# A change to a kernel

A Trainium2 kernel in raw Bass. Each change is traced through the code before it is run; then its result is given, and at the end why.

## The inputs

From the reference program:

~~~python
kernel_name = 'mk_gnn_resnorm_d4_gnn_r16_f676d5'
~~~

The reference program's inputs, by name, type and shape:

~~~text
x: float32 [6250, 16]
src: int32 [200000]
dst: int32 [200000]
edge_attr_16: float32 [200000, 16]
edge_weight: float32 [200000]
edge_weight1: float32 [200000, 1]
L1_gnn_W_msg: float32 [16, 256]
L1_gnn_b_msg: float32 [256]
L1_gnn_W_attn: float32 [16, 256]
L1_gnn_b_attn: float32 [256]
L2_gnn_W: float32 [16, 16]
L2_gnn_b: float32 [16]
L3_gnn_eps1: float32 []
L3_gnn_w1a: float32 [16, 16]
L3_gnn_b1a: float32 [16]
L3_gnn_w1b: float32 [16, 16]
L3_gnn_b1b: float32 [16]
L3_gnn_eps2: float32 []
L3_gnn_w2a: float32 [16, 16]
L3_gnn_b2a: float32 [16]
L3_gnn_w2b: float32 [16, 16]
L3_gnn_b2b: float32 [16]
~~~

## The kernel

This version passes the check below. Parts that the changes do not touch are left out, as marked.

~~~python
import concourse.bass as bass
from concourse import mybir
from contextlib import ExitStack
# ... lines 4 to 10 stand in the diff
NB = -(-(N + 1) // P)
# ... lines 12 to 17 stand in the diff
OOB = float(1 << 20)
POISON = 1e30
TINY = 1e-30
EPS = 1e-5
DC = 7
Q = 7
QW = Q * D
DW = DC * D
NCH = NB // DC
PB = 4
F = D + 1
FROM = (0, 6, 10)
NEW = (0, 6, 12, D)
# ... lines 31 to 37 stand in the diff
BF = mybir.dt.bfloat16
HF = mybir.dt.float16
I32 = mybir.dt.int32
# ... lines 41 to 43 left out
def gnn_program(nc, x, src_in, dst_in, ew_in, ew1_in, ef_in, att_w, ident, dense_w, biases, eps, out):
    es = ExitStack()
    def sb(name, shape, dt=FP):
        return es.enter_context(nc.sbuf_tensor(name, shape, dt))
    def sem(name):
        return es.enter_context(nc.semaphore(name))
    def ring(name):
        return [sem(f"{name}_{i}") for i in range(2)]
    def dram(name, shape):
        return nc.dram_tensor(name, shape, FP).ap()
    with es:
# ... lines 55 to 57 left out
        top_tab = dram("top_tab", (P * AG, DD))
        quot_tab = nc.dram_tensor("quot_tab", (K, P), HF).ap()
        src = nc.dram_tensor("src_sorted", (P, K), I32).ap()
        dst = nc.dram_tensor("dst_sorted", (P + 2, K), I32).ap()
        ew, ew1, ef = dram("ew_sorted", (P, K)), dram("ew1_sorted", (P, K)), dram("ef_sorted", (P, K * F))
        place_tab = dram("place_tab", (NN, 1))
        idm = sb("idm", [P, P])
        ones = sb("ones", [P, P])
        edgei = sb("edgei", [P, 3], I32)
# ... lines 67 to 86 stand in the diff
        place = sb("place", [P, NB])
        below = sb("below", [P, NB])
        lower = sb("lower", [P, P])
        loweri = sb("loweri", [P, P], I32)
        key = sb("key", [P, 2], I32)
        rec = sb("rec", [P, 2 + F])
# ... lines 93 to 100 stand in the diff
        mring = sb("mring", [P, 2, U])
        pring = sb("pring", [P, 2], I32)
        parts = sb("parts", [P, NB, 3, D], BF)
        amask = sb("amask", [P, R, Q])
# ... lines 105 to 108 left out
        aidx = sb("aidx", [P, 2, G], I32)
# ... lines 110 to 115 left out
        dbuf = sb("dbuf", [P, 2, G + 1, DD])
        wide_buf = sb("wide_buf", [P, (G + 1) * 2 * DD + 2 * G * DD])
        bbuf = wide_buf[:, 0:(G + 1) * 2 * DD].rearrange("p (g t c) -> p g t c", t=2, c=DD)
# ... lines 119 to 124 stand in the diff
        slices = amax[:].rearrange("p a g c -> p (a g c)")[:, 0:2 * K].rearrange("p (a k) -> p a k", a=2).bitcast(I32)
        dsti = slices[:, 0, :]
        dstf = wide_buf[:, 0:K + 2]
        srci = slices[:, 1, :]
        raw = dbuf[:].rearrange("p a g c -> p (a g c)")
        quot = raw[:, 0:R * P].bitcast(HF)[:, 0:2 * R * P].rearrange("p (a e) -> p a e", a=2)
        picked = raw[:, R * P:R * P + R * QW].rearrange("p (r q c) -> p r q c", q=Q, c=D)
        quotT = raw[:, 0:(K // DW) * P // 2].bitcast(HF).rearrange("p (c q) -> p c q", q=P)
        flat = st[:].rearrange("p a g c -> p (a g c)")
        hot = [t[:, 0:Q * R * P // 2].bitcast(BF).rearrange("p (m e) -> p m e", m=Q)
               for t in (wide_buf, flat)]
# ... lines 136 to 142 stand in the diff
                 + [z[:].rearrange("p a g c -> p (a g c)")[:, 0:SW]]]
        x0 = sb("x0", [P, NB, D])
        xa = sb("xa", [P, NB, D])
        xb = sb("xb", [P, NB, D])
        got = sb("got", [P, NB, D])
        nt = sb("nt", [P, NB, D])
# ... lines 149 to 155 stand in the diff
        st1 = sb("st1", [P, NB])
        st2 = sb("st2", [P, NB])
# ... lines 158 to 163 stand in the diff
        s_copy = sem("s_copy")
        s_part = sem("s_part")
        s_total = sem("s_total")
# ... lines 167 to 185 left out
        s_iota = sem("s_iota")
        s_chain = sem("s_chain")
        s_loop = sem("s_loop")
        s_diag = sem("s_diag")
        s_rows = sem("s_rows")
        s_pidx = ring("s_pidx")
# ... lines 192 to 197 stand in the diff
        s_tail = sem("s_tail")
        s_turn = sem("s_turn")
        s_car = sem("s_car")
        s_back = sem("s_back")
        s_lead = sem("s_lead")
        s_att = [sem(f"s_att{i}") for i in range(NCH)]
# ... lines 204 to 208 left out
        s_dcp = sem("s_dcp")
        s_dmm = sem("s_dmm")
        s_asked = sem("s_asked")
# ... lines 212 to 218 stand in the diff
        a_got = ring("a_got")
        a_z = ring("a_z")
        a_tr = ring("a_tr")
# ... lines 222 to 230 left out
        HALF = NG // 2
        AHALF = AG // 2
        block = es.enter_context(nc.Block())
        @block.sync
        def _(sp):
# ... lines 236 to 263 stand in the diff
                sp.wait_ge(q["hot"][0], done + 1)
                load_quot(2, 0)
                with sp.Fori(0, HALF - 2) as j:
                    round_(j, True, True)
                round_(HALF - 2, True, False)
                round_(HALF - 1, False, False)
# ... lines 270 to 273 left out
            def attention_moves(features):
                states = [table.rearrange("(p k) c -> p k c", p=P) for table in state_tab]
                tops = top_tab.rearrange("(p g) c -> p (g c)", p=P)
                def load(g, s):
                    sp.dma_start(aidx[:, s, :], src[:, bass.ds(g * G, G)]).then_inc(a_idx[s], 16)
                    sp.dma_start(efs[:, s, :], features[:, bass.ds(g * (G * F), G * F)]).then_inc(a_ef[s], 16)
                def load_after(j, s):
                    sp.wait_ge(a_z[s], j)
                    sp.sem_inc(s_sp, 1)
                    load(2 * j + s, s)
                def put_states(j, s):
                    sp.wait_ge(a_st[s], j + 1)
                    sp.sem_inc(s_sp, 1)
                    for t in range(2):
                        sp.dma_start(states[t][:, bass.ds((2 * j + s) * G, G), :],
                                     st[:, s, :, t * DD:(t + 1) * DD]).then_inc(a_put[s], 16)
                def put_top(j, s):
                    sp.wait_ge(a_d[s], j + 1)
                    sp.sem_inc(s_sp, 1)
                    sp.dma_start(tops[:, bass.ds((2 * j + s) * DD, DD)], smax[:, 0, :]).then_inc(a_top, 16)
                def round_(j, more):
                    for s in range(2):
                        if more:
                            load_after(j + 2, s)
                        put_states(j, s)
                        put_top(j + s, 1 - s)
# ... lines 300 to 310 left out
            def sort():
                with sp.Fori(1, P + 1) as r:
                    sp.dma_start(srci, dst_in[bass.ds(r, 1), :].rearrange("a k -> (a k)").partition_broadcast(P)).then_inc(q_row, 16)
                    sp.wait_ge(q_rowu, r)
                    sp.sem_inc(s_sp, 1)
                sp.wait_ge(q_place, 2)
                sp.dma_start(place_tab.rearrange("(p b) c -> p (b c)", p=P), place[:]).then_inc(q_placed, 16)
                with sp.Fori(0, K) as k:
# ... lines 319 to 325 left out
                    sp.sem_inc(q_load, 1)
                    sp.wait_ge(q_done, k + 1)
                    sp.sem_inc(s_sp, 1)
            for dest, source in ((src, src_in), (ew, ew_in), (dst, dst_in), (ew1, ew1_in)):
# ... lines 330 to 354 left out
        def _(pool):
            def rows_at(ap):
                return bass.IndirectOffsetOnAxis(ap=ap, axis=0)
            def gather(dest, table, idx):
                return pool.indirect_dma_start(dest, None, table, rows_at(idx))
            def scatter(table, idx, source, **kw):
                return pool.indirect_dma_start(table, rows_at(idx), source, None, **kw)
# ... lines 362 to 383 stand in the diff
                    pool.wait_ge(q["put"][s], 16 * (done + HALF))
                fixes = 2 * n if n == 0 else 2 * n + 5
                gather(lead[:], run_tab[n], fidx[:, 0:1]).then_inc(s_fixed, 16)
                pool.wait_ge(s_lead, n + (1 if n == 0 else 2))
                scatter(run_tab[n], fidx[:, 0:1], lead2[:]).then_inc(s_fixed, 16)
                pool.wait_ge(s_fixed, 16 * (fixes + 2))
                for b in range(NB):
                    gather(got[:, b, :], run_tab[n], endi[:, b:b + 1]).then_inc(s_node[n], 16)
            def attention():
                def fetch(j, s, first):
                    pool.wait_ge(a_idx[s], 16 * (j + 1))
                    if not first:
                        pool.wait_ge(a_z[s], j)
                    pool.sem_inc(s_pool, 1)
                    for k in range(G):
                        gather(hsrc[:, s, k, :], feat[1], aidx[:, s, k:k + 1]).then_inc(a_got[s], 16)
                for s in range(2):
                    fetch(0, s, True)
                with pool.Fori(1, AHALF) as j:
# ... lines 403 to 406 left out
                pool.wait_ge(a_top, 16 * AG)
                pool.wait_ge(s_tail, 2)
                for t in range(2):
                    gather(st[:, 0, 0, t * DD:(t + 1) * DD], state_tab[t], fidx[:, 0:1]).then_inc(s_fixed, 16)
                gather(smax[:, 0, :], top_tab, fidx[:, 1:2]).then_inc(s_fixed, 16)
                pool.wait_ge(s_lead, 2)
                for t in range(2):
                    scatter(state_tab[t], fidx[:, 0:1], st[:, 0, 1, t * DD:(t + 1) * DD]).then_inc(s_fixed, 16)
                pool.wait_ge(s_fixed, 16 * 7)
                for c in range(NCH):
                    if c >= len(nodes):
                        pool.wait_ge(s_attu, c - len(nodes) + 1)
                        pool.sem_inc(s_pool, 1)
                    for b in range(DC):
                        for t in range(2):
                            gather(nodes[c % len(nodes)][:, b, t, :], state_tab[t],
                                   endi[:, c * DC + b:c * DC + b + 1]).then_inc(s_att[c], 16)
            def one(table):
                return table.rearrange("p (k c) -> (p k) c", c=1)
            def sort():
                pool.iota(loweri[:], [[1, P]], base=0, channel_multiplier=-1).then_inc(q_place, 1)
                pool.wait_ge(q_placed, 16)
                with pool.Fori(0, K) as k:
                    pool.wait_ge(q_load, k + 1)
                    pool.sem_inc(s_pool, 1)
                    gather(got_place[:], place_tab, key[:, 0:1]).then_inc(q_got, 16)
                    pool.wait_ge(q_spot, k + 1)
                    pool.sem_inc(s_pool, 1)
                    scatter(one(src), spot[:, 0:1], key[:, 1:2]).then_inc(q_put[0], 16)
                    scatter(one(dst), spot[:, 1:2], key[:, 0:1]).then_inc(q_put[0], 16)
                    scatter(one(ew), spot[:, 0:1], rec[:, 0:1]).then_inc(q_put[1], 16)
                    scatter(one(ew1), spot[:, 0:1], rec[:, 1:2]).then_inc(q_put[1], 16)
                    scatter(ef.rearrange("p (k c) -> (p k) c", c=F), spot[:, 0:1], rec[:, 2:2 + F]).then_inc(q_put[2], 16)
                    scatter(place_tab, spot[:, 2:3], tcol[:, 3:4], bounds_check=NN - 1, oob_is_err=False).then_inc(q_put[2], 16)
                    for i in range(3):
                        pool.wait_ge(q_put[i], k * 32 + 32)
                        pool.sem_inc(s_pool, 1)
                    pool.sem_inc(q_done, 1)
# ... lines 445 to 453 stand in the diff
            pool.wait_ge(s_flag, 1)
            unsorted = pool.value_load(flag[0:1, 0:1], min_val=0, max_val=P * K)
            with pool.If(unsorted > 0):
# ... lines 457 to 465 left out
        def _(act):
# ... lines 467 to 471 left out
            def dense(i):
                act.wait_ge(s_dtr, i + 1)
                nc.scalar.activation(vT[0:DW, 0:PB, :], ps[0:DW, 0, 0:PB * P].rearrange("p (c q) -> p c q", q=P), ACT.Copy)
                nc.scalar.activation(vT[0:DW, PB:NCH, :], ps[0:DW, 1, 0:(NCH - PB) * P].rearrange("p (c q) -> p c q", q=P),
                                     ACT.Copy).then_inc(s_dcp, 1)
            def load_lists(src, dst, signal):
# ... lines 478 to 480 left out
                act.dma_start(srci, src).then_inc(signal, 16)
# ... lines 482 to 491 left out
            with act.If(unsorted > 0):
                act.wait_ge(q_done, K)
                load_lists(src, dst, q_again)
            act.end_ifs()
            act.wait_ge(s_quot, 3)
            act.dma_start(quot_tab.rearrange("(c r) q -> r c q", r=DW), quotT[0:DW]).then_inc(s_quots, 16)
            act.wait_ge(s_zero, 2)
            for i in range(5):
                for c in range(DC):
                    act.dma_start(bd[c * D:(c + 1) * D, i, c * D:(c + 1) * D], dense_w[i]).then_inc(s_w, 16)
            for i in range(D):
                c = sum(i >= start for start in NEW[1:3])
# ... lines 504 to 515 stand in the diff
                    dest[:, s, lo:hi, :].rearrange("p g (i o) -> p g i o", o=D),
                    ps[:, lo:hi, :].rearrange("p g (i t o) -> p g i t o", t=2, o=D)[:, :, :, which, :], ACT.Copy)
            def products(j, s, first):
                for k in range(G):
                    act.wait_ge(a_tr[s], j * G + k + 1)
                    nc.scalar.activation(zT[0:CW, (s * G + k) % 2, :], ps[0:CW, G, 0:3 * P], ACT.Copy).then_inc(a_trs[s], 1)
# ... lines 522 to 524 left out
                    if k == HG + 1 and not first:
# ... lines 526 to 539 left out
            with act.Fori(1, AHALF - 1) as j:
# ... lines 541 to 547 left out
            for c in range(NCH):
                acted[0] += 1
                act.wait_ge(s_asked, acted[0])
                nc.scalar.activation(dbuf[:, c % 2, 0:DC, :], nodes[c % len(nodes)][:, :, 0, :], ACT.Ln).then_inc(s_ln, 1)
# ... lines 552 to 561 stand in the diff
        @block.tensor
        def _(pe):
            def carry(i, tails):
                pe.wait_ge(s_tail, 1 + i)
                for c, tail in enumerate(tails):
                    w = tail.shape[1]
                    last = nc.tensor.transpose(ps[0:w, c // PB, (c % PB) * P:(c % PB + 1) * P], tail, idm[:])
                last.then_inc(s_turn, 1)
                pe.wait_ge(s_car, 1 + i)
                for c, tail in enumerate(tails):
                    w = tail.shape[1]
                    source = cT[:, c, :] if w == P else carryT[:]
                    last = nc.tensor.transpose(ps[:, 2 + c // PB, (c % PB) * P:(c % PB) * P + w], source, idm[0:w, 0:w])
                last.then_inc(s_back, 1)
            def dense(i, w, v):
                pe.wait_ge(s_din, i + 1)
                for c in range(NCH):
                    last = nc.tensor.transpose(ps[0:DW, c // PB, (c % PB) * P:(c % PB + 1) * P],
                                               v[:, c * DC:(c + 1) * DC, :].rearrange("p b c -> p (b c)"), idm[:])
                last.then_inc(s_dtr, 1)
                pe.wait_ge(s_dcp, i + 1)
                for c in range(NCH):
                    last = nc.tensor.matmul(ps[:, 2 + c // PB, (c % PB) * DW:(c % PB + 1) * DW], vT[0:DW, c, :], bd[0:DW, w, :],
                                            start=True, stop=True)
                last.then_inc(s_dmm, 1)
            def narrow_pass(n):
                q, done = narrow, n * HALF
                pe.wait_ge(s_parts, n + 1)
                def fetch(j, s, first):
# ... lines 591 to 604 stand in the diff
                with pe.Fori(1 if n == 0 else 0, HALF) as j:
                    for s in range(2):
                        fetch(j, s, False)
# ... lines 608 to 610 left out
            nc.tensor.matmul(ps[:, 5, 0:1], ones[:], fcol[:, 4:5], start=True, stop=True).then_inc(s_total, 1)
            pe.wait_ge(s_flag, 1)
            unsorted = pe.value_load(flag[0:1, 0:1], min_val=0, max_val=P * K)
            with pe.If(unsorted > 0):
                with pe.Fori(0, K) as k:
                    pe.wait_ge(q_diag, k + 1)
                    nc.tensor.matmul(ps[:, 5, 0:P], ones[:], diag[:, 0, :], start=True, stop=True).then_inc(q_all, 1)
            pe.end_ifs()
            pe.wait_ge(s_quot, 1)
            for c in range(K // DW):
                last = nc.tensor.transpose(ps[0:DW, c // PB, (c % PB) * P:(c % PB + 1) * P], quotf[:, c * DW:(c + 1) * DW], idm[:])
            last.then_inc(s_quot, 1)
            pe.wait_ge(s_diag, 1)
            nc.tensor.matmul(ps[:, 4, 0:3 * P], ones[:], diag[:].rearrange("p a q -> p (a q)"), start=True, stop=True).then_inc(s_rows, 1)
            tail = [run[:, 1, U - 1, :]]
            narrow_pass(0)
            carry(0, tail)
            pe.wait_ge(s_w, 16 * (5 * DC + D))
            def turn(j, s, k):
                for c in range(3):
                    last = nc.tensor.transpose(ps[0:CW, G, c * P:(c + 1) * P], z[:, s, k, FROM[c] * F:FROM[c] * F + CW], idm[:])
                last.then_inc(a_tr[s], 1)
            def group(j, s, old):
# ... lines 634 to 637 left out
                for k in range(G):
# ... lines 639 to 643 left out
                    for c in range(3):
                        w = (NEW[c + 1] - NEW[c]) * 2 * D
                        last = nc.tensor.matmul(ps[:, k, NEW[c] * 2 * D:NEW[c] * 2 * D + w],
                                                zT[0:CW, (s * G + k) % 2, c * P:(c + 1) * P], wsb[0:CW, c, 0:w], start=True, stop=True)
                    if k in (HG - 1, G - 1):
                        last.then_inc(a_mm[s], 1)
# ... lines 650 to 668 left out
        def _(dve):
# ... lines 670 to 672 left out
            def link(ins):
                chained[0] += 1
                ins.then_inc(s_chain, 1)
                dve.wait_ge(s_chain, chained[0])
# ... lines 677 to 679 left out
            def hold(ins):
                looped[0] += 1
                ins.then_inc(s_loop, 1)
                dve.wait_ge(s_loop, looped[0])
            def wide(ap):
                return ap.unsqueeze(2).to_broadcast([P, ap.shape[1], D])
            def everywhere(row):
                return row.unsqueeze(1).to_broadcast([P, NB, D])
            def tt(dest, a, b, op):
                return v.tensor_tensor(dest, a, b, op)
# ... lines 690 to 694 left out
            def split(features):
                link(v.tensor_copy(parts[:, :, 0, :], features[:]))
                link(tt(nt[:], features[:], parts[:, :, 0, :], ALU.subtract))
                link(v.tensor_copy(parts[:, :, 1, :], nt[:]))
                link(tt(nt[:], nt[:], parts[:, :, 1, :], ALU.subtract))
                v.tensor_copy(parts[:, :, 2, :], nt[:]).then_inc(s_parts, 1)
            def dst_list(after):
                after(v.tensor_copy(dstf[:, 1:K + 1], dsti))
                after(v.tensor_copy(edgef[:], edgei[:]))
                after(v.tensor_copy(dstf[:, 0:1], edgef[:, 0:1]))
                after(v.tensor_copy(dstf[:, K + 1:K + 2], edgef[:, 2:3]))
            def sort():
# ... lines 707 to 709 left out
                def after(ins):
                    sorted_[0] += 1
                    ins.then_inc(q_chain, 1)
                    dve.wait_ge(q_chain, sorted_[0])
# ... lines 714 to 716 left out
                after(v.tensor_copy(lower[:], loweri[:]))
                after(v.tensor_scalar(lower[:], lower[:], 0.0, None, ALU.is_lt))
                after(v.memset(place[:], 0.0))
                with dve.Fori(0, P) as r:
# ... lines 721 to 727 stand in the diff
                v.memset(tcol[:], 0.0).then_inc(q_place, 1)
                with dve.Fori(0, K) as k:
                    q_start()
                    dve.wait_ge(q_load, k + 1)
                    node, rank, equals, new, last = (tcol[:, c:c + 1] for c in range(5))
                    after(v.tensor_copy(node, key[:, 0:1]))
                    v.tensor_scalar(diag[:, 0, :], idm[:], node, None, ALU.mult).then_inc(q_diag, 1)
                    dve.wait_ge(q_all, k + 1)
                    after(v.tensor_scalar(diag[:, 1, :], ps[:, 5, 0:P], node, 0.0, ALU.is_equal, ALU.add, accum_out=equals))
                    after(tt(diag[:, 2, :], diag[:, 1, :], lower[:], ALU.mult))
                    after(v.tensor_reduce(rank, diag[:, 2, :], AX.X, ALU.add))
                    dve.wait_ge(q_got, k * 16 + 16)
                    after(tt(new, got_place[:], rank, ALU.add))
                    after(v.tensor_copy(spot[:, 0:1], new))
                    after(v.tensor_scalar(spot[:, 1:2], new, float(K), None, ALU.add))
                    after(tt(new, got_place[:], equals, ALU.add))
                    after(tt(last, equals, rank, ALU.subtract))
                    after(v.tensor_scalar(last, last, 1.5, OOB, ALU.is_gt, ALU.mult))
                    tt(spot[:, 2:3], last, node, ALU.add).then_inc(q_spot, 1)
# ... lines 747 to 749 left out
                dst_list(after)
            dve.wait_ge(s_list, 16 * 5)
            dve.wait_ge(s_iota, 5)
            link(v.tensor_copy(nid[:], nidi[:]))
            dst_list(link)
            link(tt(junk[:], dstf[:, 1:K + 1], dstf[:, 2:K + 2], ALU.is_gt))
            v.tensor_reduce(fcol[:, 4:5], junk[:], AX.X, ALU.add).then_inc(s_part, 1)
            dve.wait_ge(s_total, 1)
            v.tensor_copy(flag[:], ps[:, 5, 0:1]).then_inc(s_flag, 1)
# ... lines 759 to 764 left out
            link(v.tensor_copy(count[:], counti[:]))
            srcf, trial = quot_src, junk[:]
            link(v.tensor_copy(srcf, srci))
            link(v.tensor_scalar(srci, srcf, 1.0 / Q, None, ALU.mult))
            link(v.tensor_copy(quotf, srci))
            link(v.scalar_tensor_tensor(trial, quotf, -float(Q), srcf, ALU.mult, ALU.add))
            over = z[:].rearrange("p a g c -> p (a g c)")[:, 0:K]
            link(v.tensor_scalar(over, trial, Q - 0.5, None, ALU.is_gt))
            link(tt(quotf, quotf, over, ALU.add))
            link(v.tensor_scalar(over, trial, 0.0, None, ALU.is_lt))
            link(tt(quotf, quotf, over, ALU.subtract))
            v.scalar_tensor_tensor(rem[:], quotf, -float(Q), srcf, ALU.mult, ALU.add).then_inc(s_quot, 1)
            dve.wait_ge(s_quot, 2)
            for b in range(4):
                chunks = min(PB, K // DW - b * PB)
                last = v.tensor_copy(quotT[0:DW, b * PB:b * PB + chunks, :],
                                     ps[0:DW, b, 0:chunks * P].rearrange("p (c q) -> p c q", q=P))
            last.then_inc(s_quot, 1)
            first = dstf[:, 1:2]
            link(tt(fcol[:, 0:1], first, dstf[:, 0:1], ALU.is_equal))
            link(tt(fcol[:, 1:2], edgef[:, 0:1], edgef[:, 1:2], ALU.is_equal))
            link(tt(fcol[:, 1:2], fcol[:, 0:1], fcol[:, 1:2], ALU.mult))
            link(v.tensor_scalar(diag[:, 0, :], idm[:], first, None, ALU.mult))
            link(v.tensor_scalar(diag[:, 1, :], idm[:], fcol[:, 0:1], None, ALU.mult))
            v.tensor_scalar(diag[:, 2, :], idm[:], fcol[:, 1:2], None, ALU.mult).then_inc(s_diag, 1)
            dve.wait_ge(s_rows, 1)
# ... lines 791 to 798 stand in the diff
                v.tensor_copy(pring[:, s:s + 1], pidx[:, bass.ds(g, 1)]).then_inc(s_pidx[s], 1)
            for s in range(2):
                next_slice(s, s)
            split(x0)
            dve.wait_ge(s_quots, 16)
            link(tt(keep, dstf[:, 1:K + 1], dstf[:, 0:K], ALU.is_equal))
# ... lines 805 to 814 stand in the diff
                mask = neg if most else keep
# ... lines 816 to 838 stand in the diff
                        if more or s == 0:
                            one_hots(j + s, 1 - s, first and s == 0)
                        pick(j, s)
                        hold(v.tensor_copy(mring[:, s, :], mask[:, bass.ds(g * U, U)]))
# ... lines 843 to 850 stand in the diff
                        if not first:
                            dve.wait_ge(q["put"][s], 16 * (done + j))
                        for c in range(D):
                            last = v.tensor_tensor_scan(run[:, s, :, c], mring[:, s, :], values[:, s, :, c], run[:, 1 - s, U - 1, c:c + 1],
# ... lines 855 to 884 stand in the diff
                link(tt(tailT[:, 1:P], ps[0:D, 0, 0:P - 1], rows[0:D, CONT_NEG if most else CONT, 1:P], ALU.add if most else ALU.mult))
                v.tensor_tensor_scan(carryT[:], rows[0:D, BOTH_NEG if most else BOTH, :], tailT[:], 0.0,
                                     ALU.add if most else ALU.mult, ALU.max if most else ALU.add).then_inc(s_car, 1)
                dve.wait_ge(s_back, i + 1)
                dve.wait_ge(s_fixed, 16 * (2 * i + (1 if i == 0 else 4)))
                tt(lead2[:], lead[:], ps[:, 2, 0:D], ALU.max if most else ALU.add).then_inc(s_lead, 1)
                dve.wait_ge(s_node[n], 16 * NB)
            def layer_norm(dest, source):
                link(v.tensor_reduce(st1[:], source[:], AX.X, ALU.add))
                link(v.tensor_scalar(st1[:], st1[:], 1.0 / D, None, ALU.mult))
                link(tt(nt[:], source[:], wide(st1[:]), ALU.subtract))
# ... lines 896 to 900 left out
            def attention():
# ... lines 902 to 909 left out
                def outer(j, s, first=False):
                    dve.wait_ge(a_ef[s], 16 * (j + 1))
                    dve.wait_ge(a_got[s], (j + 1) * (16 * G))
                    if not first:
                        dve.wait_ge(a_tr[s], j * G)
                    tt(z[:, s].rearrange("p g (i f) -> p g i f", f=F),
                       efs[:, s].rearrange("p (g f) -> p g f", f=F).unsqueeze(2).to_broadcast([P, G, D, F]),
                       hsrc[:, s].unsqueeze(3).to_broadcast([P, G, D, F]), ALU.mult).then_inc(a_z[s], 1)
                def ring_copy(j, s):
                    return v.tensor_copy(aring[:, s], resets[:, :, bass.ds((2 * j + s) * G, G)])
# ... lines 920 to 986 left out
                for i in range(2 * G - 1):
                    last = maxima_turn(0, 0, i)
# ... lines 989 to 1012 left out
                for half in range(2):
# ... lines 1014 to 1019 left out
                    last = tt(ab[:, half, 1, :], m, c, ALU.subtract)
# ... lines 1021 to 1023 left out
                for t in range(4):
                    link(tt(tT[:, t, :], tT[:, t, :], ab[:, t % 2, 1, :], ALU.mult))
                    last = v.tensor_tensor_scan(cT[:, t, :], ab[:, t % 2, 0, :], tT[:, t, :], 0.0, ALU.mult, ALU.add)
                last.then_inc(s_car, 1)
                dve.wait_ge(s_back, 2)
                dve.wait_ge(s_fixed, 16 * 5)
                mine, done, w = st[:, 0, 0, :], st[:, 0, 1, :], bbuf[:, 0]
# ... lines 1031 to 1035 left out
                for t in range(2):
                    part = slice(t * DD, (t + 1) * DD)
# ... lines 1038 to 1042 left out
                def sums(c):
                    dve.wait_ge(s_att[c], 32 * DC)
# ... lines 1045 to 1060 left out
                dve.wait_ge(s_attu, NCH)
            products = [0]
            def dense(dest, ins, b, relu):
                ins.then_inc(s_din, 1)
                products[0] += 1
                dve.wait_ge(s_dmm, products[0])
                for half, (lo, hi) in enumerate(((0, PB * DC), (PB * DC, NB))):
                    link(tt(dest[:, lo:hi, :], ps[:, 2 + half, 0:(hi - lo) * D].rearrange("p (b c) -> p b c", c=D),
                            bias[:, b, :].unsqueeze(1).to_broadcast([P, hi - lo, D]), ALU.add))
                if relu:
                    link(v.tensor_scalar(dest[:], dest[:], 0.0, None, ALU.max))
# ... lines 1072 to 1074 left out
            layer_norm(xa, got).then_inc(s_feat, 1)
# ... lines 1076 to 1078 left out
            layer_norm(xb, got).then_inc(s_feat, 1)
# ... lines 1080 to 1115 left out
            tt(nt[:], got[:], wide(bad[:]), ALU.add).then_inc(s_feat, 1)
# ... lines 1117 to 1147 left out
~~~

## The check

Each version is built for the chip and then run in the instruction-level simulator with its race detector on. The run must end, and the outputs must be finite and agree with the reference within bounds. A version can fail by a data race, a semaphore race, a deadlock, NaN or inf, wrong values, a read of memory that it has not written, or a refusal by the build. The simulator fills memory that was never written with NaN and refuses most reads of bytes that still belong to an earlier tile.

## Change 1, to the kernel above

~~~diff
--- before.py
+++ after.py
@@ -4,7 +4,9 @@
 P = 128
 N, E, D = 6250, 200000, 16
 U = 28
-R = 14
+R = 16
+TB = 2
+RB = R // TB
 A = U - R
 G = 7
 K = -(-E // (P * 2 * U)) * 2 * U
@@ -12,6 +14,8 @@
 NN = P * NB
 NG = K // U
 AG = K // G
+SL = (NB + 1) // 2
+NS = 2 * SL
 DD = D * D
 TW = 2 * DD
 BIG = 1e38
@@ -31,7 +35,7 @@
 CF = 6
 CW = CF * F
 HG = 4
-assert NB % 2 == 1 and NB // 2 + 1 < NG // 2 and NB % DC == 0 and K % (2 * G) == 0 and NG >= NB and G * D == DW
+assert NB % 2 == 1 and SL < NG // 2 and NB % DC == 0 and K % (2 * G) == 0 and NG % 2 == 0 and G * D == DW and R % TB == 0
 CONT, BOTH, CONT_NEG, BOTH_NEG = range(4)
 assert NB == Q * Q and PB * QW <= 512 and R <= 4 * PB and K % DW == 0
 FP = mybir.dt.float32
@@ -67,20 +71,19 @@
         edgef = sb("edgef", [P, 3])
         resets = sb("resets", [P, 2, K])
         neg, keep = resets[:, 0, :], resets[:, 1, :]
-        nidi = sb("nidi", [P, NG + 2], I32)
-        nid = sb("nid", [P, NG + 2])
-        pidx = sb("pidx", [P, NG])
-        cle = sb("cle", [P, NG])
-        clt = sb("clt", [P, NG])
+        nidi = sb("nidi", [P, NS + 2], I32)
+        nid = sb("nid", [P, NS + 2])
+        node_id = nid[:, 1:NS]
+        pidx = sb("pidx", [P, NS])
+        cle = sb("cle", [P, NS])
         full = sb("full", [P, NB])
-        endf = sb("endf", [P, NB])
+        endf = sb("endf", [P, NS])
         endi = sb("endi", [P, NB], I32)
         counti = sb("counti", [P, 2, Q], I32)
         count = sb("count", [P, 2, Q])
         rem = sb("rem", [P, K], BF)
         fcol = sb("fcol", [P, 5])
         fidx = sb("fidx", [P, 3], I32)
-        diag = sb("diag", [P, 3, P])
         frow = sb("frow", [P, P])
         rows = sb("rows", [P, 4, P])
         flag = sb("flag", [P, 1], I32)
@@ -93,8 +96,8 @@
         got_place = sb("got_place", [P, 1])
         tcol = sb("tcol", [P, 6])
         spot = sb("spot", [P, 3], I32)
-        sidx = sb("sidx", [P, 2, U], I32)
-        wts = sb("wts", [P, 2, U])
+        sidx = sb("sidx", [P, K], I32)
+        cidx = sb("cidx", [P, 2, A], I32)
         msg = sb("msg", [P, 2, U, D])
         val = sb("val", [P, 2, U, D])
         run = sb("run", [P, 2, U, D])
@@ -119,6 +122,10 @@
         mbuf = wide_buf[:, (G + 1) * 2 * DD:].rearrange("p (a g c) -> p a g c", a=2, c=DD)
         amax = sb("amax", [P, 2, G, DD])
         smax = sb("smax", [P, G - 1, DD])
+        spare = smax[:].rearrange("p g c -> p (g c)")
+        vT = spare[:, 0:NCH * P].rearrange("p (c q) -> p c q", q=P)
+        diag = spare[:, NCH * P:(NCH + 3) * P].rearrange("p (a q) -> p a q", q=P)
+        wts = z[:].rearrange("p a g c -> p (a g c)")[:, 0:K]
         st = sb("st", [P, 2, G, TW])
         stt = sb("stt", [P, 2, DD])
         ab = sb("ab", [P, 2, 2, P])
@@ -136,7 +143,7 @@
         junk = sb("junk", [P, K])
         quotf = flat[:, 0:K]
         quot_src = flat[:, K:2 * K]
-        compared = flat[:, 0:NG * P].rearrange("p (b q) -> p b q", b=NG)
+        compared = flat[:, 0:NS * P].rearrange("p (b q) -> p b q", b=NS)
         SW = DC * 2 * DD
         nodes = [t.rearrange("p (b t c) -> p b t c", t=2, c=DD) for t in
                  [wide_buf[:, i * SW:(i + 1) * SW] for i in range(2)] + [flat[:, i * SW:(i + 1) * SW] for i in range(2)]
@@ -149,7 +156,6 @@
         nu = sb("nu", [P, NB, D])
         tT = nt[:].rearrange("p b c -> p (b c)")[:, 0:6 * P].rearrange("p (t q) -> p t q", q=P)
         cT = nu[:].rearrange("p b c -> p (b c)")[:, 0:6 * P].rearrange("p (t q) -> p t q", q=P)
-        vT = sb("vT", [P, NCH, P])
         bd = sb("bd", [P, 5, DW])
         bias = sb("bias", [P, 5, D])
         epsb = sb("epsb", [P, 2])
@@ -158,6 +164,7 @@
         st3 = sb("st3", [P, NB])
         bad = sb("bad", [P, NB])
         ps = es.enter_context(nc.psum_tensor("ps", [P, 8, 512], FP))
+        slot = [ps[:, 4 * s:4 * s + 4, :].rearrange("p b (t c) -> p (b t) c", c=P) for s in range(2)]
         s_list = sem("s_list")
         s_const = sem("s_const")
         s_zero = sem("s_zero")
@@ -192,6 +199,7 @@
         s_slice = ring("s_slice")
         s_pool = sem("s_pool")
         s_sp = sem("s_sp")
+        s_pe = sem("s_pe")
         s_idxr = sem("s_idxr")
         s_fixed = sem("s_fixed")
         s_node = [sem(f"s_node{i}") for i in range(4)]
@@ -212,7 +220,9 @@
         s_acted = sem("s_acted")
         s_ln = sem("s_ln")
         s_out = sem("s_out")
-        NARROW = ("idx", "w", "quot", "hot", "pick", "read", "got", "mul", "act", "run", "put")
+        s_sidx = sem("s_sidx")
+        s_wts = sem("s_wts")
+        NARROW = ("idx", "quot", "hot", "pick", "read", "got", "mul", "act", "run", "put")
         narrow = {k: ring(f"n_{k}") for k in NARROW}
         a_idx = ring("a_idx")
         a_ef = ring("a_ef")
@@ -236,28 +246,23 @@
             def narrow_pass(n):
                 q, done = narrow, n * HALF
                 table = run_tab[n].rearrange("(p k) c -> p (k c)", p=P)
-                def load(g, s):
-                    sp.dma_start(sidx[:, s, :], src[:, bass.ds(g * U, U)]).then_inc(q["idx"][s], 16)
-                    if n < 2:
-                        sp.dma_start(wts[:, s, :], (ew, ew1)[n][:, bass.ds(g * U, U)]).then_inc(q["w"][s], 16)
                 def load_quot(g, s):
                     sp.dma_start(quot[:, s, :], quot_tab.rearrange("k q -> (k q)")[bass.ds((g * U + A) * P, R * P)]
                                  .partition_broadcast(P)).then_inc(q["quot"][s], 16)
-                def round_(j, more, more_quot):
+                def round_(j, more_first, more_second):
                     for s in range(2):
                         sp.wait_ge(q["run"][s], done + j + 1)
                         sp.sem_inc(s_sp, 1)
                         sp.dma_start(table[:, bass.ds((2 * j + s) * (U * D), U * D)],
                                      run[:, s].rearrange("p u c -> p (u c)")).then_inc(q["put"][s], 16)
-                        if more:
-                            load(2 * j + 2 + s, s)
-                        if more_quot or (more and s == 0):
+                        if (more_first, more_second)[s]:
                             sp.wait_ge(q["hot"][1 - s], done + j + 1 + s)
                             sp.sem_inc(s_sp, 1)
                             load_quot(2 * j + 3 + s, 1 - s)
-                for s in range(2):
-                    load(s, s)
+                if n < 2:
+                    sp.dma_start(wts, (ew, ew1)[n]).then_inc(s_wts, 16)
                 if n == 0:
+                    sp.dma_start(sidx[:], src).then_inc(s_sidx, 16)
                     sp.wait_ge(s_quots, 16)
                 for s in range(2):
                     load_quot(s, s)
@@ -362,22 +367,31 @@
             def narrow_pass(n, table):
                 q, done = narrow, n * HALF
                 used = q["mul"] if n < 2 else q["run"]
-                def round_(j, first):
+                def round_(j, first, slice_):
                     for s in range(2):
-                        pool.wait_ge(q["idx"][s], 16 * (done + j + 1))
+                        pool.wait_ge(q["idx"][s], done + j + 1)
                         if not first:
                             pool.wait_ge(used[s], done + j)
                         pool.sem_inc(s_pool, 1)
                         for u in range(A):
-                            gather(msg[:, s, u, :], table, sidx[:, s, u:u + 1]).then_inc(q["got"][s], 16)
-                        if n == 0:
+                            blocks = u * RB // A
+                            if blocks:
+                                pool.wait_ge(q["pick"][s], (done + j) * RB + blocks)
+                                pool.sem_inc(s_pool, 1)
+                            gather(msg[:, s, u, :], table, cidx[:, s, u:u + 1]).then_inc(q["got"][s], 16)
+                        if slice_:
                             pool.wait_ge(s_pidx[s], j + 1)
                             pool.sem_inc(s_pool, 1)
                             gather(slices[:, s, :], dst, pring[:, s:s + 1]).then_inc(s_slice[s], 16)
                 if n == 0:
-                    round_(0, True)
-                with pool.Fori(1 if n == 0 else 0, HALF) as j:
-                    round_(j, False)
+                    round_(0, True, True)
+                    with pool.Fori(1, SL) as j:
+                        round_(j, False, True)
+                    with pool.Fori(SL, HALF) as j:
+                        round_(j, False, False)
+                else:
+                    with pool.Fori(0, HALF) as j:
+                        round_(j, False, False)
                 if n == 0:
                     pool.wait_ge(s_idxr, 1)
                 for s in range(2):
@@ -445,9 +459,9 @@
             pool.memset(bd[:], 0.0).then_inc(s_zero, 1)
             pool.memset(wsb[:], 0.0).then_inc(s_zero, 1)
             pool.memset(ones[:], 1.0).then_inc(s_zero, 1)
-            pool.iota(nidi[:, 0:NG], [[1, NG]], base=0, channel_multiplier=NB).then_inc(s_iota, 1)
-            pool.iota(nidi[:, NG:NG + 1], [[0, 1]], base=-1, channel_multiplier=K).then_inc(s_iota, 1)
-            pool.iota(nidi[:, NG + 1:NG + 2], [[0, 1]], base=-1, channel_multiplier=AG).then_inc(s_iota, 1)
+            pool.iota(nidi[:, 0:NS], [[1, NS]], base=-1, channel_multiplier=NB).then_inc(s_iota, 1)
+            pool.iota(nidi[:, NS:NS + 1], [[0, 1]], base=-1, channel_multiplier=K).then_inc(s_iota, 1)
+            pool.iota(nidi[:, NS + 1:NS + 2], [[0, 1]], base=-1, channel_multiplier=AG).then_inc(s_iota, 1)
             pool.iota(counti[:, 0, :], [[1, Q]], base=0, channel_multiplier=Q).then_inc(s_iota, 1)
             pool.iota(counti[:, 1, :], [[1, Q]], base=0, channel_multiplier=0).then_inc(s_iota, 1)
             pool.wait_ge(s_copy, 16 * 4)
@@ -504,12 +518,30 @@
                 act.dma_start(wsb[(i - FROM[c]) * F:(i - FROM[c] + 1) * F, c, (i - NEW[c]) * 2 * D:(i - NEW[c] + 1) * 2 * D],
                               att_w[:, i * 2 * D:(i + 1) * 2 * D]).then_inc(s_w, 16)
             q = narrow
-            def tanh_round(j):
+            def next_indices(g, s):
+                nc.scalar.activation(cidx[:, s, :], sidx[:, bass.ds(g * U, A)], ACT.Copy).then_inc(q["idx"][s], 1)
+            def index_round(n, j):
                 for s in range(2):
+                    act.wait_ge(q["got"][s], (n * HALF + j + 1) * (16 * A))
+                    next_indices(2 * j + 2 + s, s)
+            def index_pass(n):
+                for s in range(2):
+                    next_indices(s, s)
+                with act.Fori(0, HALF - 1) as j:
+                    index_round(n, j)
+            def tanh_round(j, more=True):
+                for s in range(2):
+                    if more:
+                        act.wait_ge(q["got"][s], (j + 1) * (16 * A))
+                        next_indices(2 * j + 2 + s, s)
                     act.wait_ge(q["mul"][s], j + 1)
                     nc.scalar.activation(val[:, s], val[:, s], ACT.Tanh).then_inc(q["act"][s], 1)
-            with act.Fori(0, HALF) as j:
+            act.wait_ge(s_sidx, 16)
+            for s in range(2):
+                next_indices(s, s)
+            with act.Fori(0, HALF - 1) as j:
                 tanh_round(j)
+            tanh_round(HALF - 1, False)
             asked(st3[:], st2[:], ACT.Sqrt)
             def copy_out(s, which, dest, lo, hi):
                 return nc.scalar.activation(
@@ -552,10 +584,13 @@
                 act.wait_ge(s_ln, c + 1)
                 nc.scalar.activation(dbuf[:, c % 2, 0:DC, :], dbuf[:, c % 2, 0:DC, :], ACT.Exp, scale=-1.0).then_inc(s_acted, 1)
             asked(st3[:], st2[:], ACT.Sqrt)
+            index_pass(1)
             dense(0)
             asked(st3[:], st2[:], ACT.Sqrt)
-            for i in range(1, 5):
-                dense(i)
+            for n in (2, 3):
+                index_pass(n)
+                dense(2 * n - 3)
+                dense(2 * n - 2)
             asked(nu[:], nt[:], ACT.Exp)
             asked(st2[:], st1[:], ACT.Ln)
             asked(st3[:], st2[:], ACT.Sqrt)
@@ -591,14 +626,16 @@
                     pe.wait_ge(q["hot"][s], done + j + 1)
                     if not first:
                         pe.wait_ge(q["read"][s], done + j)
-                    for t in range(R):
-                        for m in range(Q):
-                            for part in range(3):
-                                last = nc.tensor.matmul(
-                                    ps[:, 4 * s + t // PB, (t % PB) * QW:(t % PB + 1) * QW].rearrange("p (q c) -> p q c", c=D),
-                                    hot[s][:, m, t * P:(t + 1) * P], parts[:, m * Q:(m + 1) * Q, part, :],
-                                    start=m == 0 and part == 0, stop=m == Q - 1 and part == 2)
-                    last.then_inc(q["pick"][s], 1)
+                    pe.sem_inc(s_pe, 1)
+                    with pe.Fori(0, R // TB) as b:
+                        for i in range(TB):
+                            for m in range(Q):
+                                for part in range(3):
+                                    last = nc.tensor.matmul(
+                                        slot[s][:, bass.ds(b * TB + i, 1), 0:QW].rearrange("p a (q c) -> p (a q) c", c=D),
+                                        hot[s][:, m, bass.ds((b * TB + i) * P, P)], parts[:, m * Q:(m + 1) * Q, part, :],
+                                        start=m == 0 and part == 0, stop=m == Q - 1 and part == 2)
+                        last.then_inc(q["pick"][s], 1)
                 if n == 0:
                     for s in range(2):
                         fetch(0, s, True)
@@ -721,7 +758,7 @@
                     q_start()
                     dve.wait_ge(q_row, r * 16 + 16)
                     for b in range(NB):
-                        after(v.tensor_scalar(junk[:], srci, nid[:, b:b + 1], 0.0, ALU.is_lt, ALU.add, accum_out=below[:, b:b + 1]))
+                        after(v.tensor_scalar(junk[:], srci, node_id[:, b:b + 1], 0.0, ALU.is_lt, ALU.add, accum_out=below[:, b:b + 1]))
                     tt(place[:], place[:], below[:], ALU.add).then_inc(q_rowu, 1)
                     dve.wait_ge(q_rowu, r + 1)
                 dve.wait_ge(q_rowu, P)
@@ -791,8 +828,8 @@
             link(v.tensor_copy(frow[:], ps[:, 4, 0:P]))
             link(v.tensor_copy(rows[:, 0:2, :], ps[:, 4, P:3 * P].rearrange("p (a q) -> p a q", q=P)))
             link(v.tensor_scalar(rows[:, 2:4, :], rows[:, 0:2, :], 1.0, BIG, ALU.subtract, ALU.mult))
-            link(tt(compared, frow[:].unsqueeze(1).to_broadcast([P, NG, P]),
-                    nid[:, 0:NG].unsqueeze(2).to_broadcast([P, NG, P]), ALU.is_le))
+            link(tt(compared, frow[:].unsqueeze(1).to_broadcast([P, NS, P]),
+                    nid[:, 0:NS].unsqueeze(2).to_broadcast([P, NS, P]), ALU.is_le))
             link(v.tensor_reduce(pidx[:], compared, AX.X, ALU.add))
             link(v.tensor_scalar(pidx[:], pidx[:], 1.0, None, ALU.max))
             def next_slice(g, s):
@@ -805,10 +842,10 @@
             link(v.memset(keep[:, 0:1], 0.0))
             link(v.tensor_scalar(neg, keep, 1.0, BIG, ALU.subtract, ALU.mult))
             link(v.tensor_scalar(junk[:], dstf[:, 1:K + 1], first, 0.0, ALU.is_equal, ALU.add, accum_out=fcol[:, 2:3]))
-            link(tt(fidx[:, 0:1], fcol[:, 2:3], nid[:, NG:NG + 1], ALU.add))
+            link(tt(fidx[:, 0:1], fcol[:, 2:3], nid[:, NS:NS + 1], ALU.add))
             group_firsts = dstf[:, 1:K + 1].rearrange("p (g k) -> p g k", k=G)[:, :, 0]
             link(v.tensor_scalar(junk[:, 0:AG], group_firsts, first, 0.0, ALU.is_equal, ALU.add, accum_out=fcol[:, 3:4]))
-            link(tt(fidx[:, 1:2], fcol[:, 3:4], nid[:, NG + 1:NG + 2], ALU.add))
+            link(tt(fidx[:, 1:2], fcol[:, 3:4], nid[:, NS + 1:NS + 2], ALU.add))
             def narrow_pass(n):
                 q, done = narrow, n * HALF
                 most = n == 1
@@ -816,23 +853,19 @@
                 def one_hots(j, s, first):
                     dve.wait_ge(q["quot"][s], 16 * (done + j + 1))
                     if not first:
-                        dve.wait_ge(q["pick"][s], done + j)
+                        dve.wait_ge(q["pick"][s], (done + j) * RB)
                     for m in range(Q):
                         last = v.tensor_scalar(hot[s][:, m, :], quot[:, s, :], count[:, 0, m:m + 1], None, ALU.is_equal)
                     last.then_inc(q["hot"][s], 1)
                 def pick(j, s):
                     hold(tt(amask[:], rem[:, bass.ds((2 * j + s) * U + A, R)].unsqueeze(2).to_broadcast([P, R, Q]),
                             count[:, 1, :].unsqueeze(1).to_broadcast([P, R, Q]), ALU.is_equal))
-                    dve.wait_ge(q["pick"][s], done + j + 1)
-                    for b in range(-(-R // PB)):
-                        steps = min(PB, R - b * PB)
-                        last = tt(picked[:, b * PB:b * PB + steps],
-                                  ps[:, 4 * s + b, 0:steps * QW].rearrange("p (r q c) -> p r q c", q=Q, c=D),
-                                  amask[:, b * PB:b * PB + steps].unsqueeze(3).to_broadcast([P, steps, Q, D]), ALU.mult)
-                    last.then_inc(q["read"][s], 1)
+                    dve.wait_ge(q["pick"][s], (done + j + 1) * RB)
+                    tt(picked, slot[s][:, 0:R, 0:QW].rearrange("p r (q c) -> p r q c", c=D),
+                       amask[:].unsqueeze(3).to_broadcast([P, R, Q, D]), ALU.mult).then_inc(q["read"][s], 1)
                     dve.wait_ge(q["read"][s], done + j + 1)
                     hold(v.tensor_reduce(msg[:, s, A:U, :], picked.rearrange("p r q c -> p r c q"), AX.X, ALU.add))
-                def round_(j, more, first):
+                def round_(j, more, first, slice_=False, next_=False):
                     loop_start()
                     for s in range(2):
                         g = 2 * j + s
@@ -843,8 +876,7 @@
                         dve.wait_ge(q["got"][s], (done + j + 1) * (16 * A))
                         values = msg
                         if n < 2:
-                            dve.wait_ge(q["w"][s], 16 * (done + j + 1))
-                            tt(val[:, s], msg[:, s], wts[:, s, :].unsqueeze(2).to_broadcast([P, U, D]),
+                            tt(val[:, s], msg[:, s], wts[:, bass.ds(g * U, U)].unsqueeze(2).to_broadcast([P, U, D]),
                                ALU.mult).then_inc(q["mul"][s], 1)
                             values = val
                             dve.wait_ge(q["act"][s] if n == 0 else q["mul"][s], done + j + 1)
@@ -855,30 +887,34 @@
                                                         ALU.add if most else ALU.mult, ALU.max if most else ALU.add)
                         last.then_inc(q["run"][s], 1)
                         dve.wait_ge(q["run"][s], done + j + 1)
-                        if n == 0:
+                        if slice_:
                             dve.wait_ge(s_slice[s], 16 * (j + 1))
-                            node = nid[:, bass.ds(g, 1)]
-                            hold(v.tensor_scalar(junk[:], slices[:, s, :], node, 0.0, ALU.is_le, ALU.add,
+                            hold(v.tensor_scalar(junk[:], slices[:, s, :], nid[:, bass.ds(g, 1)], 0.0, ALU.is_le, ALU.add,
                                                  accum_out=cle[:, bass.ds(g, 1)]))
-                            hold(v.tensor_scalar(junk[:], slices[:, s, :], node, 0.0, ALU.is_lt, ALU.add,
-                                                 accum_out=clt[:, bass.ds(g, 1)]))
-                            if more:
+                            if next_:
                                 next_slice(g + 2, s)
+                if n < 2:
+                    dve.wait_ge(s_wts, 16 * (n + 1))
                 link(v.memset(run[:, 1, U - 1, :], 0.0))
                 one_hots(0, 0, n == 0)
                 if n == 0:
-                    round_(0, True, True)
-                with dve.Fori(1 if n == 0 else 0, HALF - 1) as j:
-                    round_(j, True, False)
+                    round_(0, True, True, True, True)
+                    with dve.Fori(1, SL - 1) as j:
+                        round_(j, True, False, True, True)
+                    round_(SL - 1, True, False, True)
+                    with dve.Fori(SL, HALF - 1) as j:
+                        round_(j, True, False)
+                else:
+                    with dve.Fori(0, HALF - 1) as j:
+                        round_(j, True, False)
                 round_(HALF - 1, False, False)
                 if n == 0:
-                    link(v.tensor_scalar(endf[:], pidx[:, 0:NB], -1.0, float(K), ALU.add, ALU.mult))
-                    link(tt(endf[:], endf[:], cle[:, 0:NB], ALU.add))
-                    link(v.tensor_scalar(endf[:], endf[:], -1.0, 0.0, ALU.add, ALU.max))
-                    link(tt(full[:], clt[:, 0:NB], cle[:, 0:NB], ALU.is_lt))
-                    link(v.tensor_scalar(st1[:], nid[:, 0:NB], float(N), None, ALU.is_ge))
+                    link(v.tensor_scalar(endf[:], pidx[:], -1.0, float(K), ALU.add, ALU.mult))
+                    link(tt(endf[:], endf[:], cle[:], ALU.add))
+                    link(tt(full[:], endf[:, 0:NB], endf[:, 1:NS], ALU.is_lt))
+                    link(v.tensor_scalar(st1[:], node_id, float(N), None, ALU.is_ge))
                     link(tt(full[:], full[:], st1[:], ALU.max))
-                    v.tensor_copy(endi[:], endf[:]).then_inc(s_idxr, 1)
+                    v.tensor_scalar(endi[:], endf[:, 1:NS], -1.0, 0.0, ALU.add, ALU.max).then_inc(s_idxr, 1)
                 i = 0 if n == 0 else n + 1
                 v.memset(tailT[:, 0:1], -BIG if most else 0.0).then_inc(s_tail, 1)
                 dve.wait_ge(s_turn, i + 1)
~~~

### Trace

1. Hunks in order.
- Constants: R 14→16, TB=2, RB=8, A=12; SL=25, NS=50. K=1568, NG=56, HALF=28, NB=49.
- `nid`, `nidi`, `pidx`, `cle`, `endf` resized; `clt` gone; `sidx` becomes [P,K]; `cidx` [P,2,12] added.
- `vT` and `diag` become views of `smax`; `wts` becomes a view of `z`; `compared` takes NS blocks.
- `slot` views the two PSUM halves, banks 0-3 and 4-7. Semaphores `s_pe`, `s_sidx`, `s_wts` come, ring `w` goes.
- SP: whole-array loads of `wts` and `sidx`; `load_quot` schedule rewritten.
- Pool: `cidx` indices, `pick` waits between gathers, slices only for j<25; iotas start at -1.
- ACT: `next_indices`, `index_pass`. PE: inner `Fori` over 8 blocks, `pick` incremented per block.
- DVE: `pick` thresholds times RB, single picked product, `wts` slice, new `endf`/`full`/`endi`.

2. Extents of the views. `smax` holds 6*256 = 1536 floats; `vT` takes 896, `diag` 384, end 1280. `quot` takes 2*2048 halves = 2048 floats of `raw`; `picked` ends at 2048+16*112 = 3840 of `dbuf`'s 2*8*256 = 4096. `hot` needs 7*16*128/2 = 7168; `wide_buf` has 4096+3584 = 7680 and `flat` 2*7*512 = 7168. `compared` needs 50*128 = 6400. All fit. SBUF change: `sidx` +6048, `cidx` +96, `wts` -224, `vT` -3584, `diag` -1536, `clt` -224, small ids about -96, `amask` +56: about +0.5 KiB. The total cannot be formed from the printed lines.

3. PSUM. `slot[s]` has 16 columns blocks of 128 floats, four per 2 KiB bank, so each 112-float output stays in one bank. Groups run one after another on PE, each closed before the next starts, so clearing a bank's bits harms no open group. Does DVE read a bank while PE writes it? It waits `(done + j + 1) * RB` on `pick[s]`: 8 for trip 0, all blocks done. The next PE trip for that slot waits on `read[s]` at done+j. Closed. The product spanning four banks reads one PSUM operand and one SBUF operand, which VectorE may do.

4. Pool waits. `u*8//12` gives 0,0,1,2,2,3,4,4,5,6,6,7. For (0,0) it needs up to 7 blocks, available after hot[0] of trip 0, issued by `one_hots(0, 0, ...)`. For (0,1) hot[1] comes from DVE's round 0, s=0, before DVE waits on `got[0]`. For (j+1,0) hot[0] is issued in round j, s=1, before `got[1]` is awaited. No cycle. Only PE increments `pick`, in order, so intermediate values are unambiguous.

5. Indices. `cidx[s]` for trip j+1 is written after `got[s]` reaches (j+1)*192, so all 12 gathers have landed. Pool waits idx at done+j+1; ACT increments twice before the loop and 27 trips follow for each s: 28 per pass. Integer values stay below 2^24 in the fp32 path. Last trip `tanh_round(HALF - 1, False)` adds none. A pass start is preceded on ACT by `asked` or `dense`, which depend on DVE work after the previous pass. Counts close.

6. Quot loads. Two initial, then s=0 loads 2j+3 and s=1 loads 2j+4 after `hot` of the same slot. Printed: g=2 preloaded after hot[0]; j=26 loads 55 only; j=27 none. 56 in all.

7. Slices and ends. `next_slice` seeds g=0,1; rounds 0..23 ask for g+2, reaching 49; DVE reads rounds 0..24 and Pool issues 25. `nid[0]` is 49p-1, so `endf[:,1:50]` are ends and `endf[:,0:49]` previous ends; node -1 gives pidx clamped to 1 and cle 0, end 0. `full` by end comparison is right. `sort` uses `node_id[:, b]` = 49p+b, as needed.

8. `vT` and `diag` in `smax`: diag's last PE read is the `s_rows` matmul, awaited by DVE before attention; in the sort `q_all` guards its use. `vT` is first written in `dense(0)`, after attention on DVE. `put_top` reads are covered by Pool's `a_top` wait of 16*AG. Closed.

9. `wts` in `z`. Who else touches z[:, 0:1568]? DVE setup has `over = z[:].rearrange(...)[:, 0:K]`: exactly the same bytes. It writes it by `v.tensor_scalar(over, trial, Q - 0.5, ...)`, reads it, writes it again with `is_lt` and reads it again, all before `s_quot` gets its first increment. SP's new line `sp.dma_start(wts, (ew, ew1)[n]).then_inc(s_wts, 16)` stands before `sp.wait_ge(s_quots, 16)`. Does anything earlier order them? `s_quots` is the completion that follows `s_quot` 3, hence follows `over`; it is awaited too late. DVE's own `dve.wait_ge(s_wts, 16 * (n + 1))` orders only the consumer after the DMA, not the DMA after `over`. `s_flag` fires before `over` is written, so passing the sort branch gives no cover.

10. Consequence: DVE can write `over` while, or after, the DMA fills the same floats; weights may be replaced by 0/1 and `quotf` may be corrected by weights. The lines between SP's list setup and the `narrow_pass(0)` call are left out; the former separate `wts` needed no wait there for `over`.

11. The n=1 load. `nodes` ends with a view of `z`, read by attention's final chunks. The order of SP's `narrow_pass(1)` after these rests on left-out lines, perhaps a feature store behind `s_feat`; nothing is decided here.

12. Weighing. Slots, PSUM, indices and counts close. The open place is the ew DMA into `z` against `over`, met in setup before the first round. With no printed wait between them it is an unordered write against reads and writes; wrong weights would only follow it. The forecast is a data race, with the left-out SP lines as the remaining doubt.

Verdict before the run: it fails with a data race (chance of passing: 36 in 100).

### Result

The version failed with a data race.

~~~text
RaceCondition: Single-core race (core 0)
WRITE(z) without proper synchronization with prior op WRITE(z) that updates s_wts to 16, but this WRITE only waited on s_wts >= 0. The prior op is SDMA packets on HWDGE queue of SP (qSPDynamicHW) engines 0,1,2,3,4,5,6,7,8,9,10,11,12,13,14,15 (#4 on engine 0).
Prior Instruction I-116 :  SP DMACopy out=[dt.float32@z_set:[[3808, 128], [1, 1568]]] in=[dt.float32@ew_sorted_set:[[1568, 128], [1, 1568]]] queue=qSPDynamicHW mode=Copy oob_is_err=True cce_op=AluOpType.bypass single_packet=False ant_dge_precooked=True  update:S[s_wts]+=16
Current Instruction I-5268 : DVE TensorScalarPtr wait:S[s_chain]>=11 out=[dt.float32@z_set:[[3808, 128], [1, 1568]]] in=[dt.float32@junk_set:[[1568, 128], [1, 1568]], 6.5] op0=AluOpType.is_gt reverse0=False op1=AluOpType.bypass reverse1=False apply_transpose=False is_tensor_scalar_addr=False is_scalar_tensor_tensor=False is_tensor_tensor_scan=False negate_second_output=False  update:S[s_chain]++1
~~~

## Trying a fix

Step 9 of the trace found this. The prior op I-116 is SP's `wts` load from `ew`, which raises `s_wts` to 16; the current op I-5268 is DVE's `over` write, `junk` against 6.5 (`Q - 0.5`). Both name z's first 1568 floats. The load must follow `s_quots`.

~~~diff
--- before.py
+++ after.py
@@ -260,9 +260,9 @@
                             sp.sem_inc(s_sp, 1)
                             load_quot(2 * j + 3 + s, 1 - s)
-                if n < 2:
-                    sp.dma_start(wts, (ew, ew1)[n]).then_inc(s_wts, 16)
                 if n == 0:
                     sp.dma_start(sidx[:], src).then_inc(s_sidx, 16)
                     sp.wait_ge(s_quots, 16)
+                if n < 2:
+                    sp.dma_start(wts, (ew, ew1)[n]).then_inc(s_wts, 16)
                 for s in range(2):
                     load_quot(s, s)
~~~

`s_quots` follows `s_quot` 3, hence every use of `over`, and depends on nothing from `wts`, so no cycle arises and no count changes. At n=1 `load_quot` already wrote `dbuf` at this place before the change, so attention's end was likely ordered there. The remaining risk is a fault hidden until now: PE's inner loop, the partial `pick` waits or the smax views. That risk is moderate. Chance of passing: 74 in 100.

The patched version passed the check.

The run confirms that the load behind `s_quots` removes the race; the patched version was not run on a chip. The patch cures the fault and keeps the whole change, but the load of `ew` is now issued only after the part of the setup that `s_quots` follows. "The load must follow `s_quots`" is too strong: `s_quot` at 1 already follows the last use of `over`. That attention's end is ordered before the load at n = 1 was inferred across left-out lines.

## Why change 1 failed

Before the change `wts` was an SBUF tensor of its own, so the early load could not touch `over`. The Trainium skill's DMA page gives the deciding rule: DMA engines do not wait on semaphores, so a wait has to stand on the issuing sequencer before the dispatch. The wait on `s_wts` in DVE's `narrow_pass` comes too late for `over`.

A chip could be harmed as well (not run): the weights are overwritten if the DMA lands first, and a DMA that lands between a write and a read of `over` corrupts `quotf`; only a DMA that lands after the last use of `over` does no harm.

The trace in hindsight. The forecast of the trace was right, and step 9 decided it. Step 10 gave both harmful orders; the message reports the one where the DMA is the prior write. Step 11 is loose in one detail: `nodes` has five entries, so of the seven chunks only c = 4 uses the view of `z`, and the last two use `wide_buf`. Recounted and holding: block waits 0,0,1,2,2,3,4,4,5,6,6,7, the 192 gather increments, 56 quotient loads, slices up to 49, and about 540 bytes of SBUF growth.

The doubt about left-out SP lines is settled by the message: no wait covered this pair. Step 11 rested on left-out lines and named no fault; the patched version keeps that second load into `z`, and its check reported nothing.

To carry over. When a buffer becomes a view of an existing one and its load is a DMA on another queue, list every earlier use of those bytes, setup scratch included, and find the wait on the issuing queue that comes after each use; a wait at the consumer orders only the other side.
